# A change to a kernel

A Trainium2 kernel in raw Bass. Each change is traced through the code before it is run; then its result is given, and at the end why.

## The inputs

From the reference program:

~~~python
kernel_name = 'mk_gnn_resnorm_d4_gnn_r32_04b5f3'
~~~

The reference program's inputs, by name, type and shape:

~~~text
x: float32 [3125, 128]
src: int32 [100000]
dst: int32 [100000]
edge_weight: float32 [100000]
edge_weight1: float32 [100000, 1]
L0_gnn_W_in_w: float32 [128, 128]
L0_gnn_W_in_b: float32 [128]
L0_gnn_W_upd_w: float32 [256, 128]
L0_gnn_W_upd_b: float32 [128]
L0_gnn_W_out_w: float32 [128, 128]
L0_gnn_W_out_b: float32 [128]
L0_gnn_ln1_g: float32 [128]
L0_gnn_ln1_b: float32 [128]
L0_gnn_ln2_g: float32 [128]
L0_gnn_ln2_b: float32 [128]
L0_gnn_ffn1_w: float32 [128, 512]
L0_gnn_ffn1_b: float32 [512]
L0_gnn_ffn2_w: float32 [512, 128]
L0_gnn_ffn2_b: float32 [128]
L1_gnn_W1: float32 [128, 128]
L1_gnn_W2: float32 [128, 128]
L1_gnn_b1: float32 [1, 128]
L1_gnn_b2: float32 [1, 128]
L2_gnn_W0: float32 [3, 1, 1]
L2_gnn_W1: float32 [3, 128, 128]
L2_gnn_W2: float32 [3, 128, 128]
L2_gnn_Wa: float32 [3, 257, 1]
L3_gnn_W: float32 [128, 128]
L3_gnn_att_src: float32 [1, 4, 32]
L3_gnn_att_dst: float32 [1, 4, 32]
L3_gnn_bias: float32 [128]
L3_gnn_gamma: float32 [128]
L3_gnn_beta: float32 [128]
~~~

## The kernel

This version passes the check below. Parts that the changes do not touch are left out, as marked.

~~~python
from contextlib import ExitStack, contextmanager
import numpy as np
import concourse.bass as bass
from concourse import mybir
from concourse.alu_op_type import AluOpType as ALU
F32 = mybir.dt.float32
BF16 = mybir.dt.bfloat16
I32 = mybir.dt.int32
ACT = mybir.ActivationFunctionType
AX_X = mybir.AxisListType.X
P = 128
N = 3125
E = 100000
D = 128
HEADS, HD = 4, 32
NT = -(-N // P)
NP = NT * P
TAIL = N - (NT - 1) * P
U = 16
TILES = -(-E // (P * U)) * U
ITERS = TILES // U
# ... lines 22 to 26 left out
BANK = 512
# ... lines 28 to 32 left out
G = 4
NG = U // G
PARTS = 3
STEPS = (P, PARTS, PARTS * HEADS, PARTS * 2 * HEADS)
# ... lines 37 to 42 stand in the diff
    def up(self, n=1):
        self.at += n
        return self.at
def rows_view(t):
# ... lines 47 to 53 left out
class Kernel:
    def __init__(self, nc, ctx, args, out):
        self.nc, self.ctx, self.a, self.out = nc, ctx, args, out
        self.names = 0
        signal = lambda name: Signal(ctx.enter_context(nc.semaphore(name)))
        self.pe_done, self.dve_done = signal("pe_done"), signal("dve_done")
        self.act_done, self.pool_done = signal("act_done"), signal("pool_done")
        self.dve_chain = signal("dve_chain")
# ... lines 62 to 72 stand in the diff
        self.ps = ctx.enter_context(nc.psum_tensor("ps", [P, 8 * BANK], F32))
    def sb(self, name, shape, dt=F32):
        self.names += 1
        return self.ctx.enter_context(self.nc.sbuf_tensor(f"{name}_{self.names}", shape, dt))
    @contextmanager
    def scope(self):
        outer = self.ctx
        with ExitStack() as self.ctx:
            yield
        self.ctx = outer
    def dram(self, name, shape, dt=F32):
        return self.nc.dram_tensor(name, shape, dt, kind="Internal").ap()
# ... lines 85 to 88 left out
    def load(self, pairs):
        with self.nc.Block() as block:
            @block.sync
            def _(sp):
                for to, of in pairs:
                    sp.dma_start(to, of).then_inc(self.loaded.sem, 16)
                    self.loaded.up(16)
                sp.wait_ge(self.loaded.sem, self.loaded.at)
    def _drain_banks(self, block, ready, vec, act):
        @block.vector
        def _(dve):
            for b in range(NBANK):
                if b % 2 == 0 or act is None:
                    dve.wait_ge(self.pe_done.sem, ready[b])
                    vec(*bank(b)).then_inc(self.dve_done.sem, 1)
                    self.dve_done.up()
            dve.wait_ge(self.dve_done.sem, self.dve_done.at)
        @block.scalar
        def _(sc):
            if act is None:
                return
            for b in range(NBANK):
                if b % 2 == 1 or vec is None:
                    sc.wait_ge(self.pe_done.sem, ready[b])
                    act(*bank(b)).then_inc(self.act_done.sem, 1)
                    self.act_done.up()
            sc.wait_ge(self.act_done.sem, self.act_done.at)
# ... lines 116 to 120 left out
            def _(pe):
                for i in range(NT):
                    c = slice(i * P, (i + 1) * P)
                    nc.tensor.transpose(ps[:, c], of[:, c], self.ident[:]).then_inc(self.pe_done.sem, 1)
                    self.pe_done.up()
                    if i % 4 == 3 or i == NT - 1:
                        ready.append(self.pe_done.at)
# ... lines 128 to 135 left out
    def linear_t(self, to, terms, bias=None, gelu=False):
        nc, ps = self.nc, self.ps
        ready = []
        with nc.Block() as block:
            @block.tensor
            def _(pe):
                for b in range(NBANK):
                    lo, hi = bank(b)
                    for n, (w, x) in enumerate(terms):
                        last = nc.tensor.matmul(ps[:, lo:hi], w, x[:, lo:hi], start=n == 0, stop=n == len(terms) - 1)
                    last.then_inc(self.pe_done.sem, 1)
                    ready.append(self.pe_done.up())
            if gelu:
                @block.scalar
                def _(sc):
                    for b in range(NBANK):
                        lo, hi = bank(b)
                        sc.wait_ge(self.pe_done.sem, ready[b])
                        nc.scalar.activation(to[:, lo:hi], ps[:, lo:hi], ACT.Gelu, bias=bias).then_inc(self.act_done.sem, 1)
                        self.act_done.up()
                    sc.wait_ge(self.act_done.sem, self.act_done.at)
# ... lines 157 to 172 left out
            def _(pe):
                for i in range(NT):
                    nc.tensor.matmul(ps[:, i // 4, i % 4, 0:width], x_t[:, i * P:(i + 1) * P], w,
                                     start=True, stop=True).then_inc(self.pe_done.sem, 1)
                    self.pe_done.up()
                    if i % 4 == 3 or i == NT - 1:
                        ready.append(self.pe_done.at)
# ... lines 180 to 190 left out
    def _layer_norm(self, to, x, eps, gamma, beta, squares):
# ... lines 192 to 197 left out
        with nc.Block() as block:
# ... lines 199 to 215 left out
            def _(sc):
                sc.wait_ge(self.dve_done.sem, centred)
                nc.scalar.activation(squares[:], to[:], ACT.Square).then_inc(self.act_done.sem, 1)
                sc.wait_ge(self.dve_done.sem, centred + 1)
                nc.scalar.activation(st[:, 4, :], st[:, 3, :], ACT.Sqrt).then_inc(self.act_done.sem, 1)
                self.act_done.up(2)
# ... lines 222 to 224 left out
            def _(dve):
                program(lambda ins: self.link(dve, ins))
# ... lines 227 to 229 left out
        self.before = self.sb("before", [P, P])
# ... lines 231 to 236 left out
    def _fill_constants(self, iw, ip):
        nc = self.nc
        made = self.pool_done.at
        with nc.Block() as block:
            @block.gpsimd
            def _(pool):
                nc.gpsimd.memset(self.ident[:], 0.0).then_inc(self.pool_done.sem, 1)
                nc.gpsimd.memset(self.before[:], 0.0).then_inc(self.pool_done.sem, 1)
# ... lines 245 to 254 left out
            def _(dve):
                self.link(dve, nc.vector.memset(self.zeros[:], 0.0))
                dve.wait_ge(self.pool_done.sem, self.pool_done.at)
                self.link(dve, nc.vector.tensor_copy(self.iota_w[:], iw[:]))
                self.link(dve, nc.vector.tensor_copy(self.iota_p[:], ip[:]))
                self.link(dve, nc.vector.tensor_copy(self.iota_h[:], iw[:, 0:NT]))
# ... lines 261 to 276 left out
            def _(dve):
                for n, (to, of) in enumerate(pairs):
                    dve.wait_ge(self.pe_done.sem, turned[n])
                    nc.vector.tensor_copy(to.rearrange("p (c t) -> p c t", c=CH), ps[:, n % 4, 0:CH, 0:CT]).then_inc(self.dve_done.sem, 1)
                    self.dve_done.up()
                dve.wait_ge(self.dve_done.sem, self.dve_done.at)
# ... lines 283 to 298 left out
            def _(dve):
                for n, (to, of) in enumerate(pairs):
                    dve.wait_ge(self.pe_done.sem, turned[n])
                    nc.vector.tensor_copy(to, ps[0:CT, n % 4, 0:CH, :]).then_inc(self.dve_done.sem, 1)
                    self.dve_done.up()
                dve.wait_ge(self.dve_done.sem, self.dve_done.at)
    def edge_lists(self):
# ... lines 306 to 335 left out
        tiles = lambda v: v.rearrange("(i p) f -> p i f", p=P)
# ... lines 337 to 344 left out
        self.rel_a, self.end_a, self.w_a = (self.sb(n, [P, TILES]) for n in ("rel_a", "end_a", "w_a"))
        self.dst3 = self.sb("dst3", [P, PARTS, TILES], BF16)
        self.idx_a = self.sb("idx_a", [P, TILES], I32)
# ... lines 348 to 355 left out
    def _edge_structure(self, by_b, by_c):
# ... lines 357 to 392 left out
            def _(pe):
                nc.tensor.matmul(ps[:, 0:1], self.before[:], rank[:, J - 1:J], start=True, stop=True)
                nc.tensor.matmul(ps[0:HEADS, BANK:BANK + P], self.cut_col[:, 0, :], self.ident[:], start=True, stop=True)
                nc.tensor.matmul(ps[0:HEADS, 2 * BANK:2 * BANK + P], self.cut_col[:, 1, :], self.ident[:],
                                 start=True, stop=True).then_inc(self.pe_done.sem, 1)
                self.pe_done.up()
# ... lines 399 to 407 left out
        rank_d, end_d = self.dram("rank_d", [EP]), self.dram("end_d", [EP])
        self.neg_d = self.dram("neg_d", [EP], BF16)
# ... lines 410 to 422 left out
        def _(link):
# ... lines 424 to 426 left out
            for n, k in enumerate(STEPS):
                link(v.tensor_scalar(bases[:, n, :], base_f[:], k / P, None, ALU.mult))
            link(v.tensor_tensor(rel_f[:], rank_c[:], base_f[:].unsqueeze(2).to_broadcast([CT, CH, P]), ALU.subtract))
# ... lines 430 to 436 left out
        base_d = self.dram("base_d", [len(STEPS), TILES], I32)
        self.lo_d, self.rel_d = self.dram("lo_d", [EP], BF16), self.dram("rel_d", [EP], BF16)
        with nc.allow_non_contiguous_dma(reason="784 window bases, once"):
            self.load([(base_d[n].rearrange("(c t o) -> t c o", c=CH, o=1), bases[:, n, :].unsqueeze(2)) for n in range(len(STEPS))]
# ... lines 441 to 443 left out
        self.c_to_a([(self.rel_a[:], rel_f), (self.end_a[:], end_c), (self.w_a[:], w_c), (self.dst_a[:], dst_f),
                     (self.src_a[:], src_f), (self.hi_a[:], hi_f)])
        @self.dve_steps
        def _(link):
# ... lines 448 to 489 stand in the diff
        v = self.nc.vector
        link(v.tensor_copy(parts[0], of))
        link(v.tensor_tensor(rest, of, parts[0], ALU.subtract))
# ... lines 493 to 495 left out
    def clear_accumulator(self):
        nc = self.nc
        with nc.Block() as block:
            @block.tensor
            def _(pe):
                for b in range(8):
                    nc.tensor.matmul(self.ps[:, b * BANK:(b + 1) * BANK], self.zeros[:, 0:P], self.zeros[:], start=True, stop=True)
    def _accumulate(self, pe, tile0, buffer, regs, rows, extra, tiles=range(G)):
        nc, ps = self.nc, self.ps
        for k in tiles:
            w = pe.snap(regs[k], min_val=0, max_val=LASTB)
            for half in range(2):
                ind = self.ind[:, buffer, k, half * P:(half + 1) * P]
                last = nc.tensor.matmul(ps[:, bass.ds(w + half * P, D)], ind, rows[k], start=False, stop=True, skip_group_check=True)
            if extra is not None:
                values, width = extra
                x = pe.snap(regs[G + k], min_val=0, max_val=LASTB // P * width)
                for half in range(2):
                    ind = self.ind[:, buffer, k, half * P:(half + 1) * P].bitcast(BF16)[:, 1::2]
                    last = nc.tensor.matmul(ps[:, bass.ds(x + (EXTRA + half * width), width)], ind,
                                            values[:, :, bass.ds(tile0 + k, 1)], start=False, stop=True, skip_group_check=True)
        if tiles[-1] == G - 1:
            last.then_inc(self.tiles_summed.sem, 1)
    def _bases(self, pe, tile0, regs, extra):
# ... lines 520 to 553 stand in the diff
                        if heads:
                            last = nc.vector.tensor_scalar(ind, self.iota_w[:], self.rel_a[:, col], None, ALU.is_equal)
                        else:
# ... lines 557 to 606 stand in the diff
            self.ind = self.sb("ind", [P, 2, G, 2 * P])
            self.scan = self.sb("scan", [P, 2, G * P])
            self.back = self.sb("back", [P, 2, G, D])
            self.mask = self.sb("mask", [P, NG, G * P], BF16)
            self._max_pass(table)
    def _max_pass(self, table):
# ... lines 613 to 616 left out
        @self.dve_steps
        def _(link):
            link(nc.vector.memset(scan[:], -BIG))
        extra = (self.dst3, PARTS)
# ... lines 621 to 629 stand in the diff
                    for g in range(NG):
                        sp.wait_ge(self.scanned.sem, scanned0 + i * NG + g + 1)
                        sp.dma_start(self.mask[:, g, :], self.neg_d.rearrange("(a n) -> a n", a=1)[
                            :, bass.ds(i * (U * P) + g * G * P, G * P)].to_broadcast([P, G * P])).then_inc(self.mask_in[g].sem, 16)
            @block.vector
            def _(dve):
                dve.sem_inc(self.rows_turned.sem, NG)
                dve.sem_inc(self.scanned.sem, NG)
                dve.sem_inc(self.turned_out.sem, 1)
                dve.sem_inc(self.tiles_summed.sem, 2)
                with dve.Fori(0, ITERS) as i:
                    for g in range(NG):
                        dve.wait_ge(self.tiles_summed.sem, summed0 + 1 + i * NG + g)
                        for k in range(G):
                            col = bass.ds(i * U + g * G + k, 1)
                            last = nc.vector.tensor_scalar(self.ind[:, g % 2, k, :], self.iota_w[:], self.rel_a[:, col],
                                                           self.end_a[:, col], ALU.is_equal, ALU.mult)
                        last.then_inc(self.ind_built.sem, 1)
                        dve.wait_ge(self.rows_turned.sem, turned0 + NG + 1 + i * NG + g)
# ... lines 649 to 654 left out
            def _(sc):
                with sc.Fori(0, ITERS) as i:
                    for g in range(NG):
                        sc.wait_ge(self.scan_turned.sem, out0 + 1 + i * NG + g)
                        sc.wait_ge(self.tiles_summed.sem, summed0 + 1 + i * NG + g)
                        nc.scalar.copy(back[:, g % 2], ps[:, TURN:TURN + G * P].rearrange(
                            "p (t f) -> p t f", t=G)).then_inc(self.turned_out.sem, 1)
            @block.tensor
            def _(pe):
                with ExitStack() as st:
                    regs = [st.enter_context(nc.tensor.register(f"window{n}_{self.names}")) for n in range(2 * G)]
                    def turn_in(i, g):
                        pe.wait_ge(self.gathered[g].sem, gathered0 + (i + 1) * 16 * G)
                        pe.wait_ge(self.turned_out.sem, drained0 + 1 + i * NG + g)
                        for k in range(G):
                            last = nc.tensor.transpose(ps[:, TURN + k * P:TURN + (k + 1) * P], self.rows[:, g * G + k, :], self.ident[:])
                        last.then_inc(self.rows_turned.sem, 1)
# ... lines 672 to 676 left out
                    def sum_half(i, g, half):
                        if half == 0:
                            self._bases(pe, i * U + g * G, regs, extra)
                            pe.wait_ge(self.turned_out.sem, drained0 + 2 + i * NG + g)
                            pe.wait_ge(self.ind_built.sem, built0 + 1 + i * NG + g)
                        self._accumulate(pe, i * U + g * G, g % 2, regs, [back[:, g % 2, k, :] for k in range(G)], extra,
                                         range(2 * half, 2 * half + 2))
                    def groups(i, first):
                        for g in range(NG):
                            before = None if first and g == 0 else (i, g - 1) if g else (i - 1, NG - 1)
# ... lines 687 to 703 left out
        self.ind_built.up(q)
        for g in range(NG):
            self.gathered[g].up(16 * G * ITERS)
            self.mask_in[g].up(16 * ITERS)
# ... lines 708 to 713 left out
        def _(link):
            link(v.tensor_reduce(node[:], ps[:, EXTRA:EXTRA + NT * PARTS].rearrange("p (i s) -> p i s", s=PARTS), AX_X, ALU.add))
            link(v.tensor_scalar(none[:], node[:], 0.5, float(FARIDX), ALU.is_lt, ALU.mult))
            link(v.tensor_scalar(node[:], node[:], -1.0, None, ALU.add))
            link(v.tensor_tensor(self.node_i[:], node[:], none[:], ALU.add))
    def to_nodes(self, dram, to, width=D):
        nc, ps = self.nc, self.ps
        with self.scope():
            self._to_nodes(dram, self.sb("by_rank", [P, NT, D + HEADS]), width)
        self.load([(to, dram.rearrange("(i p) f -> p i f", p=P))])
    def _to_nodes(self, dram, out, width):
        nc, ps = self.nc, self.ps
        with nc.Block() as block:
            @block.vector
            def _(dve):
                for b in range(NBANK):
                    lo, hi = bank(b)
                    nc.vector.tensor_copy(out[:, lo // D:hi // D, 0:D], ps[:, lo:hi].rearrange("p (i f) -> p i f", f=D)).then_inc(self.dve_done.sem, 1)
# ... lines 732 to 737 left out
            def _(pool):
                pool.wait_ge(self.dve_done.sem, self.dve_done.at)
                for i in range(NT):
                    nc.gpsimd.indirect_dma_start(
                        out=dram, out_offset=bass.IndirectOffsetOnAxis(ap=self.node_i[:, i:i + 1], axis=0),
                        in_=out[:, i, 0:width], in_offset=None, bounds_check=NP - 1, oob_is_err=False,
# ... lines 744 to 759 stand in the diff
        vtab = self.dram(f"vtab{self.names}", [NP, 2 * HEADS])
        self.names += 1
        self.load([(vtab.rearrange("(i p) k -> p i k", p=P), v_nodes)])
        v_rank = self.v_rank
        vr = v_rank[:, :, 0:kv]
        @self.dve_steps
        def _(link):
            link(v.memset(v_rank[:], 0.0))
        with nc.Block() as block:
            @block.gpsimd
            def _(pool):
                for i in range(NT):
                    nc.gpsimd.indirect_dma_start(
                        out=v_rank[:, i, :], out_offset=None, in_=vtab, bounds_check=NP - 1, oob_is_err=False,
                        in_offset=bass.IndirectOffsetOnAxis(ap=self.node_i[:, i:i + 1], axis=0)).then_inc(self.stored.sem, 16)
                    self.stored.up(16)
                pool.wait_ge(self.stored.sem, self.stored.at)
        u3 = self.u3[:, :, 0:ku, :]
        v3 = self.v3[:, 0:NT * 3 * kv].rearrange("p (i s k) -> p s i k", s=3, k=kv)
        @self.dve_steps
        def _(link):
            self.split(link, u, [u3[:, n] for n in range(3)], self.rest[:, 0:ku * NT].rearrange("p (k i) -> p k i", k=ku))
            self.split(link, vr, [v3[:, n] for n in range(3)], self.rest[:, 0:NT * kv].rearrange("p (i k) -> p i k", k=kv))
        hot0, picked0, read0 = self.hot_built.at, self.picked.at, self.pick_read.at
        lo0, rel0 = self.lo_in[0].at, self.rel_in[0].at
# ... lines 785 to 791 stand in the diff
                    for h in range(2):
                        sp.wait_ge(self.hot_built.sem, hot0 + 1 + i * 2 + h)
                        sp.dma_start(self.lo_b[:, h, :], row(self.lo_d, i, h)).then_inc(self.lo_in[h].sem, 16)
                        sp.dma_start(self.rel_b[:, h, :], row(self.rel_d, i, h)).then_inc(self.rel_in[h].sem, 16)
            @block.tensor
            def _(pe):
                with ExitStack() as st:
                    regs = [st.enter_context(nc.tensor.register(f"window{n}_{self.names}")) for n in range(H8)]
                    with pe.Fori(0, ITERS) as i:
                        for h in range(2):
                            pe.load(regs, self.base[0:1, 1, bass.ds(i * U + h * H8, H8)])
                            pe.wait_ge(self.hot_built.sem, hot0 + 3 + i * 2 + h)
                            pe.wait_ge(self.pick_read.sem, read0 + 1 + i * 2 + h)
                            for k in range(H8):
                                c = slice(k * P, (k + 1) * P)
                                at = h * 2 * BANK + k * P
                                for n in range(3):
                                    nc.tensor.matmul(ps[:, at:at + ku * NT], self.lo_hot[:, h, c],
                                                     u3[:, n].rearrange("p k i -> p (k i)"), start=n == 0, stop=n == 2)
                                w = pe.snap(regs[k], min_val=0, max_val=(LASTB // P) * 3 * kv)
                                at = (4 + h) * BANK + k * 3 * kv
                                for half in range(2):
                                    last = nc.tensor.matmul(ps[:, at:at + 3 * kv], self.rel_hot[:, h, half, c],
                                                            self.v3[:, bass.ds(w + half * 3 * kv, 3 * kv)],
# ... lines 816 to 818 left out
            def _(dve):
                dve.sem_inc(self.hot_built.sem, 2)
                dve.sem_inc(self.picked.sem, 2)
                dve.sem_inc(self.pick_read.sem, 2)
                def build(i, h):
# ... lines 824 to 829 left out
                    v.tensor_tensor(self.hi_mask[:, h], self.iota_h[:].unsqueeze(1).to_broadcast([P, H8, NT]),
                                    self.hi16_a[:, bass.ds(i * U + h * H8, H8)].unsqueeze(2).to_broadcast([P, H8, NT]),
                                    ALU.is_equal).then_inc(self.hot_built.sem, 1)
                def read(i, h):
                    chain0 = self.dve_chain.at
                    dve.wait_ge(self.picked.sem, picked0 + 3 + i * 2 + h)
                    lo = ps[:, h * 2 * BANK:(h + 1) * 2 * BANK].rearrange("p (t c) -> p t c", c=P)[:, :, 0:ku * NT]
                    hi = ps[:, (4 + h) * BANK:(4 + h) * BANK + H8 * 3 * kv].rearrange("p (t s k) -> p t k s", s=3, k=kv)
# ... lines 838 to 840 left out
                    v.tensor_tensor(prod, lo.rearrange("p t (k i) -> p t k i", k=ku),
                                    self.hi_mask[:, h].unsqueeze(2).to_broadcast([P, H8, ku, NT]), ALU.mult).then_inc(self.dve_chain.sem, 1)
                    v.tensor_reduce(vs, hi, AX_X, ALU.add).then_inc(self.dve_chain.sem, 1)
# ... lines 844 to 918 left out
    def _softmax_b(self, k, q, slope, dist, own, lg_d, al_d, by_b):
# ... lines 920 to 930 left out
        def _(link):
            if dist is not None:
                link(v.scalar_tensor_tensor(out=l[:, 0, :], in0=self.w1_b[:], scalar=dist, in1=l[:, 0, :],
                                            op0=ALU.mult, op1=ALU.add))
            link(v.scalar_tensor_tensor(out=l[:, 0:q, :], in0=l[:, 0:q, :], scalar=slope, in1=l[:, 0:q, :], op0=ALU.mult, op1=ALU.max))
            scans(link, ("neg_f", "neg_g"), ALU.add, ALU.max, -BIG)
        self._carries(f, g, k, True)
        @self.dve_steps
        def _(link):
            link(v.tensor_tensor(m[:, 0:k, :], f[:, 0:k, :], g[:, 0:k, :], ALU.max))
            for n in range(k):
                for d, cut in enumerate(("cut_f", "cut_g")):
# ... lines 943 to 948 left out
        with nc.Block() as block:
            @block.scalar
            def _(sc):
                nc.scalar.activation(l[:, 0:q, :], l[:, 0:q, :], ACT.Exp)
        @self.dve_steps
        def _(link):
            scans(link, ("go_f", "go_g"), ALU.mult, ALU.add, 0.0)
        self._carries(f, g, k, False)
        @self.dve_steps
        def _(link):
            link(v.tensor_tensor(m[:, 0:k, :], f[:, 0:k, :], g[:, 0:k, :], ALU.add))
            link(v.tensor_tensor(m[:, 0:k, :], m[:, 0:k, :], l[:, 0:k, :], ALU.subtract))
            for n in range(k):
                for d, open_ in enumerate(("open_f", "open_g")):
# ... lines 963 to 972 left out
    def store_table(self, rows):
        self.load([(self.table.rearrange("(i p) f -> p i f", p=P), rows[:].rearrange("p (i f) -> p i f", f=D))])
# ... lines 975 to 977 left out
        return [self.sb(n, [P, NP]) for n in names]
    def run(self):
        self.constants()
# ... lines 981 to 986 stand in the diff
            self.edge_lists()
        self.edge_structure()
        with self.scope():
# ... lines 990 to 993 left out
            def _(link):
                link(self.nc.vector.tensor_copy(self.z[:], self.x[:]))
            self.load([(kept, rows_view(self.x))])
        with self.scope():
# ... lines 998 to 1003 left out
    def layer_of_maxima(self):
        a, v, x, y, z, view = self.a, self.nc.vector, self.x, self.y, self.z, rows_view
        with self.scope():
# ... lines 1007 to 1011 left out
            def _(link):
                link(v.memset(x[:], 0.0))
# ... lines 1014 to 1029 left out
            self.max_pass(self.table)
            self.rank_nodes()
            with self.scope():
# ... lines 1033 to 1035 left out
                def _(link):
                    link(v.tensor_tensor(view(y), agg[:], view(y), ALU.subtract))
                    link(v.scalar_tensor_tensor(out=view(y), in0=agg[:], scalar=LOWEST / 3, in1=view(y),
                                                op0=ALU.is_gt, op1=ALU.mult))
# ... lines 1040 to 1045 left out
            with self.scope():
# ... lines 1047 to 1053 left out
        def _(link):
            link(v.tensor_tensor(x[:], x[:], z[:], ALU.add))
        self.layer_norm(x, x, 1e-5)
# ... lines 1057 to 1065 stand in the diff
            b1, b2, b = (self.sb(n, [P, 1]) for n in ("b1", "b2", "b"))
            agg = self.sb("agg", [P, NT, D])
            with nc.allow_non_contiguous_dma(reason="biases of 128 values as columns"):
                self.load([(w1[:], a["L1_gnn_W1"]), (w2[:], a["L1_gnn_W2"]),
# ... lines 1070 to 1072 left out
            def _(link):
                link(v.tensor_tensor(view(y), agg[:], view(x), ALU.add))
                link(v.tensor_tensor(view(z), agg[:], view(x), ALU.mult))
                link(v.tensor_tensor(b[:], b1[:], b2[:], ALU.add))
# ... lines 1077 to 1081 left out
        def _(link):
            link(v.scalar_tensor_tensor(out=y[:], in0=y[:], scalar=0.2, in1=y[:], op0=ALU.mult, op1=ALU.max))
            link(v.tensor_tensor(z[:], y[:], y[:], ALU.mult))
            link(v.tensor_reduce(st[:, 0, :], view(z), AX_X, ALU.add))
        with nc.Block() as block:
            @block.scalar
            def _(sc):
                nc.scalar.activation(st[:, 1, :], st[:, 0, :], ACT.Sqrt)
        @self.dve_steps
        def _(link):
            link(v.tensor_scalar(st[:, 1, :], st[:, 1, :], 1e-12, None, ALU.max))
            link(v.reciprocal(st[:, 2, :], st[:, 1, :]))
            link(v.tensor_tensor(view(y), view(y), st[:, 2, :].unsqueeze(2).to_broadcast([P, NT, D]), ALU.mult))
            link(v.tensor_tensor(x[:], x[:], y[:], ALU.add))
        self.layer_norm(x, x, 1e-5)
    def attention_buffers(self):
        sb = self.sb
# ... lines 1099 to 1106 left out
        self.u_n = sb("u_n", [P, HEADS, NT])
        self.v_n = sb("v_n", [P, NT, 2 * HEADS])
    def layer_of_attention(self):
        a, v, y, z, view, att = self.a, self.nc.vector, self.y, self.z, rows_view, self.att
        uv, u_n, v_n = self.uv, self.u_n, self.v_n
        dist = self.sb("dist", [P, 3])
        @self.dve_steps
        def _(link):
            link(v.memset(v_n[:], 0.0))
        for r in range(3):
            with self.scope():
# ... lines 1118 to 1128 left out
                self.linear_rows(view(z), t1, w2[:], D)
            @self.dve_steps
            def _(link):
                link(v.tensor_copy(u_n[:, 0:1, :], uv[:, :, 0:1].rearrange("p i k -> p k i")))
# ... lines 1133 to 1145 stand in the diff
                @self.dve_steps
                def _(link):
                    link(v.tensor_tensor(view(z), view(z), agg[:], ALU.add))
                    link(v.tensor_scalar(z[:], z[:], 0.0, None, ALU.max))
# ... lines 1150 to 1152 left out
        def _(link):
            link(v.tensor_tensor(z[:], y[:], z[:], ALU.add))
        self.layer_norm(z, z, 1e-5)
        self.load([(kept, view(z))])
    def layer_of_heads(self):
        a, v, y, z, view, att = self.a, self.nc.vector, self.y, self.z, rows_view, self.att
        uv, u_n, v_n = self.uv, self.u_n, self.v_n
        gamma, beta, bias = self.matrices("gamma", "beta", "bias")
        with self.scope():
# ... lines 1162 to 1164 left out
            def _(link):
                link(v.memset(att[:], 0.0))
            with self.nc.allow_non_contiguous_dma(reason="256 attention weights as columns"):
                self.load([(w[:], a["L3_gnn_W"]), (gamma[:], on_all(a["L3_gnn_gamma"])), (beta[:], on_all(a["L3_gnn_beta"])),
                           (bias[:], on_all(a["L3_gnn_bias"]))]
                          + [(att[h * HD:(h + 1) * HD, s * HEADS + h:s * HEADS + h + 1], column(a[n][0, h]))
                             for s, n in enumerate(("L3_gnn_att_src", "L3_gnn_att_dst")) for h in range(HEADS)])
# ... lines 1172 to 1175 left out
            self.linear_rows(uv[:], t2, att[:], 2 * HEADS)
        @self.dve_steps
        def _(link):
            link(v.tensor_copy(u_n[:], uv[:, :, 0:HEADS].rearrange("p i k -> p k i")))
# ... lines 1180 to 1191 stand in the diff
                link(v.tensor_tensor(self.self_a[:], self.self_a[:], self.end_a[:].unsqueeze(1).to_broadcast([P, HEADS, TILES]), ALU.mult))
            with self.scope():
                self3 = self.sb("self3", [P, PARTS, HEADS, TILES], BF16)
                with self.scope():
                    rest = self.sb("rest", [P, HEADS, TILES])
# ... lines 1197 to 1203 stand in the diff
            self.to_nodes(self.agg3, agg[:], D + HEADS)
            @self.dve_steps
            def _(link):
                for h in range(HEADS):
                    link(v.tensor_tensor(view(y)[:, :, h * HD:(h + 1) * HD], view(y)[:, :, h * HD:(h + 1) * HD],
                                        agg[:, :, D + h:D + h + 1].to_broadcast([P, NT, HD]), ALU.mult))
                link(v.tensor_tensor(view(y), view(y), agg[:, :, 0:D], ALU.add))
                link(v.tensor_tensor(view(y), view(y), bias[:].unsqueeze(1).to_broadcast([P, NT, D]), ALU.add))
        self.layer_norm(y, y, 1e-5, gamma, beta)
        @self.dve_steps
        def _(link):
            link(v.tensor_scalar(y[:], y[:], 0.0, None, ALU.max))
            link(v.tensor_tensor(z[:], z[:], y[:], ALU.add))
        self.layer_norm(z, z, 1e-5)
def graph_layers(nc, args, out):
    with ExitStack() as ctx:
        Kernel(nc, ctx, args, out).run()
def kernel(**inputs):
# ... lines 1222 to 1225 left out
    for name, value in inputs.items():
        value = np.ascontiguousarray(value)
        arrays[f"in_{name}"] = value
        args[name] = nc.dram_tensor(f"in_{name}", value.shape, mybir.dt.from_np(value.dtype), kind="ExternalInput").ap()
    out = nc.dram_tensor("out_x", (N, D), F32, kind="ExternalOutput").ap()
# ... lines 1231 to 1233 left out
~~~

## The check

Each version is built for the chip and then run in the instruction-level simulator with its race detector on. The run must end, and the outputs must be finite and agree with the reference within bounds. A version can fail by a data race, a semaphore race, a deadlock, NaN or inf, wrong values, a read of memory that it has not written, or a refusal by the build. The simulator fills memory that was never written with NaN and refuses most reads of bytes that still belong to an earlier tile. The race detector takes semaphore waits and drains, with what follows from them, as order. Queue order serves between TensorE's matmuls and transposes, except in the row-tile case below; on another engine it does not order a compute instruction's write after an earlier compute instruction's read, whatever the distance. It also counts as data races, when nothing orders them, two engines on one PSUM bank and 32-partition quadrant, reads included; two matmuls from different row tiles of one tiling mode into one bank and quadrant; and two Pool instructions in which different Q7 cores both read or both write the same 16 partitions, the cores being counted from each operand's start partition. A wait on an engine's compute instruction covers its earlier compute instructions. Most reads of SBUF or PSUM bytes last written under another tensor's name are refused, padding included.

## Change 1, to the kernel above

~~~diff
--- before.py
+++ after.py
@@ -37,6 +37,7 @@
 EXTRA = NP
 TURN = 7 * BANK
 H8 = U // 2
+AHEAD = 100
 class Signal:
     def __init__(self, sem):
         self.sem, self.at = sem, 0
@@ -62,11 +63,12 @@
         self.loaded, self.stored = signal("loaded"), signal("stored")
         self.idx_staged, self.group_begun = signal("idx_staged"), signal("group_begun")
         self.ind_built, self.tiles_summed = signal("ind_built"), signal("tiles_summed")
-        self.rows_moved = signal("rows_moved")
         self.rows_turned, self.scanned = signal("rows_turned"), signal("scanned")
         self.scan_turned, self.turned_out = signal("scan_turned"), signal("turned_out")
         self.hot_built, self.picked, self.pick_read = signal("hot_built"), signal("picked"), signal("pick_read")
         self.gathered = [Signal(ctx.enter_context(nc.semaphore(f"gathered{g}"))) for g in range(NG)]
+        self.rows_kept = [Signal(ctx.enter_context(nc.semaphore(f"rows_kept{g}"))) for g in range(NG)]
+        self.ahead_in = [Signal(ctx.enter_context(nc.semaphore(f"ahead_in{s}"))) for s in range(NG)]
         self.mask_in = [Signal(ctx.enter_context(nc.semaphore(f"mask_in{g}"))) for g in range(NG)]
         self.lo_in = [Signal(ctx.enter_context(nc.semaphore(f"lo_in{g}"))) for g in range(2)]
         self.rel_in = [Signal(ctx.enter_context(nc.semaphore(f"rel_in{g}"))) for g in range(2)]
@@ -448,42 +450,44 @@
             link(v.tensor_copy(self.idx_a[:], self.src_a[:]))
             link(v.tensor_copy(self.hi16_a[:], self.hi_a[:]))
             self.split(link, self.dst_a[:], [self.dst3[:, n] for n in range(PARTS)], rest[:])
-    def _gathers(self, block, table, freed, loops=((0, ITERS, NG, 0),), tile0=0):
+    def _gathers(self, block, table, wait_free, tile0=0, iters=ITERS):
         nc = self.nc
-        staged0, freed0 = self.idx_staged.at, freed.at
+        staged0 = self.idx_staged.at
         @block.gpsimd
         def _(pool):
-            for lo, hi, slots, skip in loops:
-                with pool.Fori(lo, hi) as i:
-                    for g in range(NG):
-                        pool.wait_ge(freed.sem, freed0 + skip + i * slots + g + 1)
-                        nc.gpsimd.tensor_copy(self.idx_now[:, g * G:(g + 1) * G],
-                                              self.idx_a[:, bass.ds(tile0 + i * U + g * G, G)]).then_inc(self.idx_staged.sem, 1)
-                        pool.wait_ge(self.loaded.sem, self.loaded.at)
-                        pool.wait_ge(self.idx_staged.sem, staged0 + 1 + i * NG + g)
-                        pool.sem_inc(self.group_begun.sem, 1)
-                        for k in range(G):
-                            t = g * G + k
-                            nc.gpsimd.indirect_dma_start(
-                                out=self.rows[:, t, :], out_offset=None, in_=table,
-                                in_offset=bass.IndirectOffsetOnAxis(ap=self.idx_now[:, t:t + 1], axis=0),
-                            ).then_inc(self.gathered[g].sem, 16)
-        self.idx_staged.up(NG * loops[-1][1])
-    def _prefetch(self, block, table, tiles):
-        nc, iters = self.nc, tiles // U
-        gathered0, moved0 = self.gathered[0].at, self.rows_moved.at
-        self._gathers(block, table, self.rows_moved, ((0, iters, NG, 0),))
+            with pool.Fori(0, iters) as i:
+                for g in range(NG):
+                    wait_free(pool, i, g)
+                    nc.gpsimd.tensor_copy(self.idx_now[:, g * G:(g + 1) * G],
+                                          self.idx_a[:, bass.ds(tile0 + i * U + g * G, G)]).then_inc(self.idx_staged.sem, 1)
+                    pool.wait_ge(self.loaded.sem, self.loaded.at)
+                    pool.wait_ge(self.idx_staged.sem, staged0 + 1 + i * NG + g)
+                    pool.sem_inc(self.group_begun.sem, 1)
+                    for k in range(G):
+                        t = g * G + k
+                        nc.gpsimd.indirect_dma_start(
+                            out=self.rows[:, t, :], out_offset=None, in_=table,
+                            in_offset=bass.IndirectOffsetOnAxis(ap=self.idx_now[:, t:t + 1], axis=0),
+                        ).then_inc(self.gathered[g].sem, 16)
+        self.idx_staged.up(NG * iters)
+    def _gather_ahead(self, block, table, groups):
+        nc, iters = self.nc, groups // NG
+        gathered0, kept0 = self.gathered[0].at, self.rows_kept[0].at
+        self._gathers(block, table, lambda pool, i, g: pool.wait_ge(self.rows_kept[g].sem, kept0 + 16 * i), iters=iters)
         @block.scalar
         def _(sc):
-            sc.sem_inc(self.rows_moved.sem, NG)
             with sc.Fori(0, iters) as i:
                 for g in range(NG):
                     sc.wait_ge(self.gathered[g].sem, gathered0 + (i + 1) * 16 * G)
-                    nc.scalar.copy(self.early[:, bass.ds(i * U + g * G, G), :],
-                                   self.rows[:, g * G:(g + 1) * G, :]).then_inc(self.rows_moved.sem, 1)
-        self.rows_moved.up(NG + NG * iters)
+                    sc.dma_start(self.ahead_group(i * NG + g), self.rows[:, g * G:(g + 1) * G, :].rearrange(
+                        "p t f -> p (t f)")).then_inc(self.rows_kept[g].sem, 16)
+            for g in range(NG):
+                sc.wait_ge(self.rows_kept[g].sem, kept0 + 16 * iters)
         for g in range(NG):
+            self.rows_kept[g].up(16 * iters)
             self.gathered[g].up(16 * G * iters)
+    def ahead_group(self, n):
+        return self.ahead[bass.ds(n, 1)].rearrange("a p f -> p (a f)")
     def load_bases(self, width):
         self.load([(self.base[0:1, n, :], self.base_d[k:k + 1, :]) for n, k in ((0, 0), (1, STEPS.index(width)))])
     def split(self, link, of, parts, rest):
@@ -520,34 +524,63 @@
         pe.load(regs[:G], self.base[0:1, 0, bass.ds(tile0, G)])
         if extra is not None:
             pe.load(regs[G:], self.base[0:1, 1, bass.ds(tile0, G)])
-    def sum_pass(self, table, alpha, heads=False, extra=None, early=0):
-        with self.scope():
-            self.ind = self.sb("ind", [P, 3, G, 2 * P])
-            self._sum_pass(table, alpha, heads, extra, early)
+    def sum_pass(self, table, alpha, heads=False, extra=None, ahead=0):
+        with self.scope():
+            self._ring()
+            self.ind = self.sb("ind", [P, 2, G, 2 * P])
+            self._sum_pass(table, alpha, heads, extra, ahead)
     def _ring(self):
         self.idx_now = self.sb("idx_now", [P, U], I32)
         self.rows = self.sb("rows", [P, U, D])
-    def _sum_pass(self, table, alpha, heads, extra, early):
+    def _sum_pass(self, table, alpha, heads, extra, ahead):
         nc = self.nc
         self.clear_accumulator()
         self.load_bases(extra[1] if extra else P)
-        iters = ITERS - early // U
-        both = min(early // G, iters)
-        late = early // G - both
-        EARLY = 2
+        iters = ITERS - ahead // NG
+        slots = ahead // iters // 2 * 2
+        order = [kind for g in range(NG) for kind in
+                 [("ahead", s) for s in range(slots) if s * NG // slots == g] + [("ring", g)]]
+        step, late = len(order), ahead - slots * iters
+        assert step % 2 == 0 and 0 <= late
+        at = {kind: n for n, kind in enumerate(order)}
         summed0, built0, gathered0 = self.tiles_summed.at, self.ind_built.at, self.gathered[0].at
-        self.tiles_summed.up(NG)
-        freed = Signal(self.tiles_summed.sem)
-        freed.at = summed0
-        loops = ((0, both, NG + 1, 0), (both, iters, NG, both))
-        loops = [loop for loop in loops if loop[0] < loop[1]]
-        with nc.Block() as block:
-            self._gathers(block, table, freed, loops, early)
+        ahead0 = self.ahead_in[0].at
+        early = self.sb("early", [P, max(slots, 1), G, D])
+        self.tiles_summed.up(step)
+        def rows_in(engine, kind, n, i):
+            if kind == "ring":
+                engine.wait_ge(self.gathered[n].sem, gathered0 + (i + 1) * 16 * G)
+            else:
+                engine.wait_ge(self.ahead_in[n].sem, ahead0 + (i + 1) * 16)
+        def place(kind, n, k=None):
+            rows = self.rows[:, n * G:(n + 1) * G, :] if kind == "ring" else early[:, n]
+            return rows if k is None else rows[:, k, :]
+        def groups(i):
+            for kind, n in order:
+                yield (i * step + at[kind, n], kind, n, (ahead * G + i * U + n * G) if kind == "ring" else (i * slots + n) * G, i)
+        def late_groups():
+            for m in range(late):
+                yield iters * step + m, "ahead", m % slots, (iters * slots + m) * G, iters + m // slots
+        with nc.Block() as block:
+            self._gathers(block, table, lambda pool, i, g: pool.wait_ge(self.tiles_summed.sem, summed0 + i * step + at["ring", g] + 1),
+                          ahead * G, iters)
+            if ahead:
+                @block.sync
+                def _(sp):
+                    with sp.Fori(0, iters) as i:
+                        for s in range(slots):
+                            sp.wait_ge(self.tiles_summed.sem, summed0 + i * step + at["ahead", s] + 1)
+                            sp.dma_start(early[:, s].rearrange("p t f -> p (t f)"), self.ahead_group(i * slots + s)).then_inc(self.ahead_in[s].sem, 16)
+                    for m in range(late):
+                        before = iters * step + at["ahead", m] if m < slots else (iters + 1) * step + m - slots
+                        sp.wait_ge(self.tiles_summed.sem, summed0 + before + 1)
+                        sp.dma_start(early[:, m % slots].rearrange("p t f -> p (t f)"),
+                                     self.ahead_group(iters * slots + m)).then_inc(self.ahead_in[m % slots].sem, 16)
             @block.vector
             def _(dve):
-                dve.sem_inc(self.tiles_summed.sem, NG)
-                def build(n, tile0, buffer, rows, ring=None):
-                    dve.wait_ge(self.tiles_summed.sem, summed0 + NG - 1 + n)
+                dve.sem_inc(self.tiles_summed.sem, step)
+                def build(number, kind, n, tile0, i, buffer):
+                    dve.wait_ge(self.tiles_summed.sem, summed0 + step - 1 + number)
                     for k in range(G):
                         col = bass.ds(tile0 + k, 1)
                         ind = self.ind[:, buffer, k, :]
@@ -557,50 +590,36 @@
                             last = nc.vector.tensor_scalar(ind, self.iota_w[:], self.rel_a[:, col], alpha[:, 0, col],
                                                            ALU.is_equal, ALU.mult)
                     if heads:
-                        if ring:
-                            g, i = ring
-                            dve.wait_ge(self.gathered[g].sem, gathered0 + (i + 1) * 16 * G)
-                        v = rows.rearrange("p t (h c) -> p t h c", h=HEADS)
+                        rows_in(dve, kind, n, i)
+                        v = place(kind, n).rearrange("p t (h c) -> p t h c", h=HEADS)
                         al = alpha[:, :, bass.ds(tile0, G)].rearrange("p h t -> p t h").unsqueeze(3)
                         last = nc.vector.tensor_tensor(v, v, al.to_broadcast([P, G, HEADS, HD]), ALU.mult)
                     last.then_inc(self.ind_built.sem, 1)
-                for lo, hi, slots, skip in loops:
-                    with dve.Fori(lo, hi) as i:
-                        if slots > NG:
-                            build(i * slots, i * G, EARLY, self.early[:, bass.ds(i * G, G), :])
-                        for g in range(NG):
-                            build(skip + i * slots + slots - NG + g, early + i * U + g * G, g % 2,
-                                  self.rows[:, g * G:(g + 1) * G, :], (g, i))
-                for n in range(late):
-                    build(both + iters * NG + n, (both + n) * G, EARLY if n % 2 == 0 else 0,
-                          self.early[:, (both + n) * G:(both + n + 1) * G, :])
+                with dve.Fori(0, iters) as i:
+                    for m, group in enumerate(groups(i)):
+                        build(*group, m % 2)
+                for m, group in enumerate(late_groups()):
+                    build(*group, m % 2)
             @block.tensor
             def _(pe):
                 with ExitStack() as st:
                     regs = [st.enter_context(nc.tensor.register(f"window{n}_{self.names}")) for n in range(2 * G if extra else G)]
-                    def total(n, tile0, buffer, rows, ring=None):
+                    def total(number, kind, n, tile0, i, buffer):
                         self._bases(pe, tile0, regs, extra)
-                        pe.wait_ge(self.ind_built.sem, built0 + 1 + n)
-                        if ring:
-                            g, i = ring
-                            pe.wait_ge(self.gathered[g].sem, gathered0 + (i + 1) * 16 * G)
-                        self._accumulate(pe, tile0, buffer, regs, rows, extra)
-                    if early:
-                        pe.wait_ge(self.rows_moved.sem, self.rows_moved.at)
-                    for lo, hi, slots, skip in loops:
-                        with pe.Fori(lo, hi) as i:
-                            if slots > NG:
-                                total(i * slots, i * G, EARLY, [self.early[:, bass.ds(i * G + k, 1), :] for k in range(G)])
-                            for g in range(NG):
-                                total(skip + i * slots + slots - NG + g, early + i * U + g * G, g % 2,
-                                      [self.rows[:, g * G + k, :] for k in range(G)], (g, i))
-                    for n in range(late):
-                        total(both + iters * NG + n, (both + n) * G, EARLY if n % 2 == 0 else 0,
-                              [self.early[:, (both + n) * G + k, :] for k in range(G)])
-        self.tiles_summed.up(NG * iters + early // G)
-        self.ind_built.up(NG * iters + early // G)
+                        pe.wait_ge(self.ind_built.sem, built0 + 1 + number)
+                        rows_in(pe, kind, n, i)
+                        self._accumulate(pe, tile0, buffer, regs, [place(kind, n, k) for k in range(G)], extra)
+                    with pe.Fori(0, iters) as i:
+                        for m, group in enumerate(groups(i)):
+                            total(*group, m % 2)
+                    for m, group in enumerate(late_groups()):
+                        total(*group, m % 2)
+        self.tiles_summed.up(step * iters + late)
+        self.ind_built.up(step * iters + late)
         for g in range(NG):
             self.gathered[g].up(16 * G * iters)
+        for s in range(slots):
+            self.ahead_in[s].up(16 * (iters + len(range(s, late, slots))))
     def max_pass(self, table):
         with self.scope():
             self._ring()
@@ -621,9 +640,7 @@
         summed0, built0, gathered0, mask0 = self.tiles_summed.at, self.ind_built.at, self.gathered[0].at, self.mask_in[0].at
         turned0, scanned0, out0, drained0 = self.rows_turned.at, self.scanned.at, self.scan_turned.at, self.turned_out.at
         with nc.Block() as block:
-            freed = Signal(self.rows_turned.sem)
-            freed.at = turned0
-            self._gathers(block, table, freed)
+            self._gathers(block, table, lambda pool, i, g: pool.wait_ge(self.rows_turned.sem, turned0 + i * NG + g + 1))
             @block.sync
             def _(sp):
                 with sp.Fori(0, ITERS) as i:
@@ -744,16 +761,17 @@
                     ).then_inc(self.stored.sem, 16)
                     self.stored.up(16)
                 pool.wait_ge(self.stored.sem, self.stored.at)
-    def edge_logits(self, u, v_nodes, ku, kv, table, early):
+    def edge_logits(self, u, v_nodes, ku, kv, table, ahead):
         with self.scope():
             sb = self.sb
+            self._ring()
             self.lo_b, self.rel_b = sb("lo_b", [P, 2, H8 * P], BF16), sb("rel_b", [P, 2, H8 * P], BF16)
             self.lo_hot, self.rel_hot = sb("lo_hot", [P, 2, H8 * P], BF16), sb("rel_hot", [P, 2, 2, H8 * P], BF16)
             self.hi_mask = sb("hi_mask", [P, 2, H8, NT], BF16)
             self.prod = sb("prod", [P, 2, H8 * ku * NT])
             self.us, self.vs = sb("us", [P, 2, H8, HEADS]), sb("vs", [P, 2, H8, 2 * HEADS])
-            self._edge_logits(u, v_nodes, ku, kv, table, early)
-    def _edge_logits(self, u, v_nodes, ku, kv, table, early):
+            self._edge_logits(u, v_nodes, ku, kv, table, ahead)
+    def _edge_logits(self, u, v_nodes, ku, kv, table, ahead):
         nc, ps = self.nc, self.ps
         v = nc.vector
         self.load_bases(PARTS * kv)
@@ -785,7 +803,7 @@
         W = H8 * P
         row = lambda t, i, h: t.rearrange("(a n) -> a n", a=1)[:, bass.ds(i * (U * P) + h * W, W)].to_broadcast([P, W])
         with nc.Block() as block:
-            self._prefetch(block, table, early)
+            self._gather_ahead(block, table, ahead)
             @block.sync
             def _(sp):
                 with sp.Fori(0, ITERS) as i:
@@ -981,6 +999,7 @@
         self.stat = self.sb("stat", [P, 6, NT])
         self.node_i = self.sb("node_i", [P, NT], I32)
         self.y, self.z = self.nodes("y", "z")
+        self.ahead = self.dram("ahead", [AHEAD, P, G * D])
         self.table, self.kept = self.dram("table", [NP, D]), self.dram("kept", [NP, D])
         kept = self.kept.rearrange("(i p) f -> p i f", p=P)
         with self.scope():
@@ -1057,9 +1076,7 @@
     def layer_of_sums(self):
         nc, a, v, x, y, z, view, st = self.nc, self.a, self.nc.vector, self.x, self.y, self.z, rows_view, self.stat
         self.store_table(x)
-        with self.scope():
-            self._ring()
-            self.sum_pass(self.table, self.w_a[:].unsqueeze(1))
+        self.sum_pass(self.table, self.w_a[:].unsqueeze(1))
         with self.scope():
             t1, t2, t3 = self.nodes("t1", "t2", "t3")
             w1, w2 = self.matrices("w1", "w2")
@@ -1133,13 +1150,11 @@
                 link(v.tensor_copy(v_n[:, :, 0:1], uv[:, :, 1:2]))
                 link(v.tensor_tensor(dist[:, 2:3], dist[:, 0:1], dist[:, 1:2], ALU.mult))
             with self.scope():
-                early = 160
+                ahead = 68
                 self.lg_a = self.sb("lg_a", [P, 1, TILES])
-                self._ring()
-                self.early = self.sb("early", [P, early, D])
-                self.edge_logits(u_n[:, 0:1, :], v_n[:], 1, 1, self.table, early)
+                self.edge_logits(u_n[:, 0:1, :], v_n[:], 1, 1, self.table, ahead)
                 self.segment_softmax(1, 0.01, dist=dist[:, 2:3])
-                self.sum_pass(self.table, self.lg_a, early=early)
+                self.sum_pass(self.table, self.lg_a, ahead=ahead)
             with self.scope():
                 agg = self.sb("agg", [P, NT, D])
                 self.to_nodes(self.agg, agg[:])
@@ -1180,12 +1195,10 @@
             link(v.tensor_copy(v_n[:, :, 0:HEADS], uv[:, :, HEADS:]))
             link(v.tensor_tensor(v_n[:, :, HEADS:], uv[:, :, 0:HEADS], uv[:, :, HEADS:], ALU.add))
         with self.scope():
-            early = 32
+            ahead = AHEAD
             self.lg_a = self.sb("lg_a", [P, HEADS, TILES])
             self.self_a = self.sb("self_a", [P, HEADS, TILES])
-            self._ring()
-            self.early = self.sb("early", [P, early, D])
-            self.edge_logits(u_n[:], v_n[:], HEADS, 2 * HEADS, self.table, early)
+            self.edge_logits(u_n[:], v_n[:], HEADS, 2 * HEADS, self.table, ahead)
             self.segment_softmax(HEADS, 0.2, own=True)
             @self.dve_steps
             def _(link):
@@ -1197,7 +1210,7 @@
                     @self.dve_steps
                     def _(link):
                         self.split(link, self.self_a[:], [self3[:, n] for n in range(PARTS)], rest[:])
-                self.sum_pass(self.table, self.lg_a, heads=True, early=early,
+                self.sum_pass(self.table, self.lg_a, heads=True, ahead=ahead,
                               extra=(self3[:].rearrange("p s k t -> p (s k) t"), PARTS * HEADS))
         with self.scope():
             agg = self.sb("agg", [P, NT, D + HEADS])
~~~

### Trace

1. The hunks in the diff's order.
 - `AHEAD = 100`, a count of groups.
 - Signals: `rows_moved` goes; `rows_kept[0..3]` and `ahead_in[0..3]` come.
 - `_gathers` takes a `wait_free` callback and a single loop; it touches `idx_now`, `rows`, `gathered`.
 - `_prefetch` becomes `_gather_ahead`: ScalarE's queue DMAs `rows` to DRAM `ahead`, counted in `rows_kept[g]`.
 - `ahead_group(n)` views one [P, G*D] group of `ahead`.
 - `sum_pass` allocates its own ring, `ind` falls from 3 to 2 buffers, and `early` becomes [P, slots, G, D], refilled by SP under `ahead_in[s]`.
 - `max_pass` passes its old wait as a lambda.
 - `edge_logits` allocates its ring and calls `_gather_ahead`.
 - `run` adds DRAM `ahead` [100, 128, 512].
 - The layers: sums use 0 groups, attention 68, heads 100.

2. Constants. NT = 25, NP = 3200, TILES = 784, ITERS = 49, NG = 4, G = 4.
 - Sums, ahead 0: iters 49, slots 0, `order` is ring 0..3, step 4, late 0. `range(0)` means `// slots` never runs.
 - Attention, ahead 68: iters 49 - 17 = 32, slots 68//32//2*2 = 2, order a0 r0 r1 a1 r2 r3, step 6, late 68 - 64 = 4.
 - Heads, ahead 100: iters 49 - 25 = 24, slots 100//24//2*2 = 4, order a0 r0 a1 r1 a2 r2 a3 r3, step 8, late 4.
 The assert holds in all three. Ring tiles start at 272 or 400 and run 512 or 384, both ending at 784. Ahead groups cover 68 or 100 once each, so tile coverage is complete.

3. Does `_gather_ahead` overwrite `rows` too soon? Pool waits `rows_kept[g] >= kept0 + 16 * i`. Trip 0 passes at once into fresh slots. Trip 1 needs 16, the completion of that group's store, which itself waited `gathered[g]` for 64. Only one store per g is in flight, so the count cannot be filled by another; the Trainium skill's DMA page says only the full 16 means the data landed. `idx_now` is covered by the same chain. Last trip for 68 is i = 16, for 100 i = 24; the queue then waits `kept0 + 16 * iters` for each g. All four `rows_kept` advance equally, so the shared `kept0` is right for each.

4. DRAM `ahead` before its read: group numbers `i*NG+g` run 0..67 or 0..99, inside AHEAD. Every store is waited on ScalarE before its block ends, and the reading block comes later. Reuse in the next round: PE waits every `ahead_in` load in the preceding `sum_pass`, late ones included, provided those waits end.

5. Are the `ind` buffers safe with two? `build` waits `summed0 + step - 1 + number`. After the seed of `step`, group j done gives `summed0 + step + j + 1`, so group number - 2 is finished. Step is even and `iters * step` is even, so `m % 2` keeps parity into the late groups. This closes.

6. Ring and early slot freeing. Pool waits `summed0 + i*step + at["ring", g] + 1`: trip 0 is met by the seed, trip 1 by that slot's own group of trip 0. SP uses the same form for `("ahead", s)`. Late, attention: m = 0, 1 wait on the last loop groups at 0 and 3; m = 2 waits `summed0 + 33*6 + 1`, which is late group 0 done. Heads have late = slots, so only the first branch. In the heads case DVE scales the rows in place before PE reads, ordered by `ind_built`; the increment in `_accumulate` comes after both. No overwrite found.

7. Space and names. Attention's `early` goes from 160*512 = 80 KiB to 2*4*512 = 4 KiB per partition; heads go from 16 KiB to 8 KiB, and `ind` drops 4 KiB. The footprint shrinks. `early` is written by SP before any read, and `idx_now`, `rows` by Pool and the gathers, under their own names.

8. Do the waits on `ahead_in` start from the right base? `ahead0 = self.ahead_in[0].at` is one number, applied to every slot: `engine.wait_ge(self.ahead_in[n].sem, ahead0 + (i + 1) * 16)`. The tail is `for s in range(slots): self.ahead_in[s].up(16 * (iters + len(range(s, late, slots))))`, so only the slots in use advance. An attention pass with slots 2 advances `ahead_in[0]` and `[1]` by 16*(32 + 2) = 544. The physical counts match. `ahead_in[2]` and `[3]` stay at 0, both in `.at` and on the chip. Within attention this is harmless, because rounds r = 0, 1, 2 all use only slots 0 and 1, based at 0, 544, 1088.

9. Then heads. After three rounds `ahead_in[0].at` = 1632. Heads set slots 4 and `ahead0` = 1632. Trip 0, order number 4 is `("ahead", 2)`: DVE, with `heads` true, calls `rows_in` and waits `ahead_in[2] >= 1648`. PE needs that `ind_built` and would make the same wait. SP in trip 0 sends one load to slot 2, raising the semaphore from 0 to 16.

10. Can more loads lift it to 1648? SP trip 1, s = 0 needs group 0 done, s = 1 needs group 2 done; both finish. s = 2 waits `summed0 + 8 + 4 + 1`, meaning group 4 done, which is the very group DVE is stuck on. Even all 25 loads for slot 2 would reach only 400. DVE, PE, SP and Pool stand still.

11. Could the layer order avoid it? The calls in `run` are in lines left out, but heads read `L3_gnn_*`, sums read `L1_gnn_*` and attention lies between them in the code. Were heads first, all four slots would advance by 400 and attention would pass; the printed names point the other way. No printed line raises `ahead_in[2]` or `[3]` elsewhere, or clears any of them.

12. Other places. `max_pass` keeps the same threshold `turned0 + i*NG + g + 1`. The `(a f)` merge in `ahead_group` has a of size 1. The store and load are plain same-dtype copies from ScalarE's and SP's queues, which the Trainium skill's DMA page permits. No earlier race or refusal appears.

13. Weighing. Gathering, freeing and buffering all count correctly. The single fault is the shared `ahead0` over slot semaphores that advanced unequally; it is independent of schedule and stops the heads' sum pass in its first trip at slot 2. The expected result is a hang in the last layer.

Verdict before the run: it deadlocks (chance of passing: 4 in 100).

### Result

The version deadlocked.

~~~text
DeadlockException: Deadlock detected!
simulate(): machine quiescent with 5 timeline(s) still parked — deadlock:
  Core 0: PE waits for DVE, DVE waits for SP, SP waits for PE.
  The program has branches, so an instruction said to be still to come may never run.
  Core 0: PE is stuck at I-15759 (EventSemaphore, just before kernel.py:513): ind_built (Sem109) is 984 and must be >= 985. DVE I-14785 (TensorTensor, kernel.py:596) adds 1 on each pass of its loop, and DVE is stuck in that loop at I-14937; 11 more instructions would add to it.
  Core 0: DVE is stuck at I-14937 (RegisterAlu, just before kernel.py:596): ahead_in2 (Sem128) is 16 and must be >= 1648. SP I-14714 (DMACopy, kernel.py:573) adds 16 on each pass of its loop, and SP is stuck in that loop at I-17999; 1 more instruction would add to it.
  Core 0: SP is stuck at I-17999 (FusedRegOps, just before kernel.py:573): tiles_summed (Sem110) is 1016 and must be >= 1017. PE I-15251 (Matmult, kernel.py:519) adds 1 on each pass of its loop, and PE is stuck in that loop at I-15759; 11 more instructions would add to it.
  Core 0: PL is stuck at I-17994 (FusedRegOps, just before kernel.py:461): tiles_summed (Sem110) is 1016 and must be >= 1018. PE I-15251 (Matmult, kernel.py:519) adds 1 on each pass of its loop, and PE is stuck in that loop at I-15759; 11 more instructions would add to it.
  ... the rest is left out
~~~

## Trying a fix

Steps 8 to 10 found this fault: `ahead_in2` is 16 where DVE demands 1648, slot 0's 1632 plus 16. SP's 1017 and PL's 1018 follow from it. Each slot is given its own base. The other printed shared bases advance equally.

~~~diff
--- before.py
+++ after.py
@@ -545,5 +545,5 @@
         at = {kind: n for n, kind in enumerate(order)}
         summed0, built0, gathered0 = self.tiles_summed.at, self.ind_built.at, self.gathered[0].at
-        ahead0 = self.ahead_in[0].at
+        ahead0 = [slot.at for slot in self.ahead_in]
         early = self.sb("early", [P, max(slots, 1), G, D])
         self.tiles_summed.up(step)
@@ -552,5 +552,5 @@
                 engine.wait_ge(self.gathered[n].sem, gathered0 + (i + 1) * 16 * G)
             else:
-                engine.wait_ge(self.ahead_in[n].sem, ahead0 + (i + 1) * 16)
+                engine.wait_ge(self.ahead_in[n].sem, ahead0[n] + (i + 1) * 16)
         def place(kind, n, k=None):
             rows = self.rows[:, n * G:(n + 1) * G, :] if kind == "ring" else early[:, n]
~~~

In the heads pass slots 0 and 1 now start at 1632 and slots 2 and 3 at 0, so trip 0 waits for 1648 or 16, exactly one load. Attention keeps its thresholds, and with no slots the list is unused. No memory or instruction is added. The risk left includes what DVE and PE do in the heads pass from the wait in group 4 on, which never ran, such as in-place scaling on `early` slots 2 and 3, and the four late groups. Their recounted thresholds close, so a pass is likely. Chance of passing: 93 in 100.

The patched version passed the check.

The run confirms the cause, and the heads pass now ends with right values; the patched version was not run on a chip. The patch cures the fault and gives up no overlap and no part of the change. "The other printed shared bases advance equally" goes too far for `lo0` and `rel0`: the lines that raise those counts are left out, so for them it is a guess, though the printed loop loads both halves equally often.

## Why change 1 failed

The deciding rule comes from the code's own arithmetic: a wait's base must equal the running count of the very semaphore it waits on. Before the change the waits on the gathered rows kept to this: `rows_moved` was one semaphore with its own count, and every element of `gathered` rose alike. A chip would hang too (not run), since the hang page of the Trainium skill lists unsatisfiable semaphore waits as a cause.

The trace in hindsight. The verdict before the run was right. Steps 8 to 10 decided it, and their arithmetic holds.

Step 11 rested on left-out calls in `run` and inferred the layer order from names. The result settles it: the printed threshold requires the three attention rounds to come before the heads.

The patched version leaves the ring, early-slot and `ind` waits of steps 3, 5 and 6 unchanged and passes, which agrees with those steps closing.

To carry over. When a change adds an array of per-slot semaphores and the number of slots in use differs between calls, compare each slot's running count with the base its waits use, carried through all the calls in order; a base taken from slot 0 holds only if every slot that the call uses has advanced as far as slot 0.
